# A change to a kernel

A Trainium2 kernel in Tile. Each change is traced through the code before it is run; then its result is given, and at the end why.

## The inputs

From the reference program:

~~~python
kernel_name = 'mk_gnn_preln_d1_gnn_r8_ca77dd'
_drawn_inputs = setup_inputs
def setup_inputs(seed: int=0):
    np.random.seed(seed)
    _w = jnp.asarray
    def _rec_inputs():
        import jax
        import jax.numpy as jnp
        _gk = jax.random.key(seed)
        x = -0.000202 + 1 * jax.random.normal(jax.random.fold_in(_gk, 1), (6250, 128), jnp.float32)
        src = jax.random.randint(jax.random.fold_in(_gk, 2), (200000,), 0, 6250, jnp.int32)
        dst = jnp.minimum((6250 * jax.random.uniform(jax.random.fold_in(_gk, 3), (200000,)) ** 2.0).astype(jnp.int32), 49999)
        _o = jnp.argsort(dst, stable=True)
        src = src[_o]
        dst = dst[_o]
        edge_attr_20 = jax.random.uniform(jax.random.fold_in(_gk, 11), (200000, 20), jnp.float32, 0.0, 1)
        edge_weight1 = jax.random.uniform(jax.random.fold_in(_gk, 13), (200000, 1), jnp.float32, 0.0, 1)
        return (x, src, dst, edge_attr_20, edge_weight1)
    x, src, dst, edge_attr_20, edge_weight1 = _rec_inputs()
    def _L0_gnn_setup():
        import jax, jax.numpy as jnp
        import numpy as np
        N_ATOMS = 6250
        N_PAIRS = 200000
        F = 128
        NF = 128
        RBF = 20
        LOG2 = float(np.log(2.0))
        def shifted_softplus(x):
            return jax.nn.softplus(x) - LOG2
        key = jax.random.key(seed)
        ks = jax.random.split(key, 12)
        inv = lambda n: 1.0 / np.sqrt(n)
        return {'atomic_embedding': jax.random.normal(ks[0], (N_ATOMS, F), jnp.float32), 'pair_indices': jax.random.randint(ks[1], (2, N_PAIRS), 0, N_ATOMS, jnp.int32), 'f_ij': jax.random.uniform(ks[2], (N_PAIRS, RBF), jnp.float32), 'f_ij_cutoff': jax.random.uniform(ks[3], (N_PAIRS, 1), jnp.float32), 'W_in': jax.random.normal(ks[4], (F, NF), jnp.float32) * inv(F), 'W_f1': jax.random.normal(ks[5], (RBF, NF), jnp.float32) * inv(RBF), 'b_f1': jnp.zeros((NF,), jnp.float32), 'W_f2': jax.random.normal(ks[6], (NF, NF), jnp.float32) * inv(NF), 'b_f2': jnp.zeros((NF,), jnp.float32), 'W_o1': jax.random.normal(ks[7], (NF, F), jnp.float32) * inv(NF), 'b_o1': jnp.zeros((F,), jnp.float32), 'W_o2': jax.random.normal(ks[8], (F, F), jnp.float32) * inv(F), 'b_o2': jnp.zeros((F,), jnp.float32)}
    _L0_gnn_all = _L0_gnn_setup()
    _L0_gnn_in = {k: v for k, v in _L0_gnn_all.items() if k in ('W_in', 'W_f1', 'b_f1', 'W_f2', 'b_f2', 'W_o1', 'b_o1', 'W_o2', 'b_o2')}
    del _L0_gnn_all
    return {'x': x, 'src': src, 'dst': dst, 'edge_attr_20': edge_attr_20, 'edge_weight1': edge_weight1, 'L0_gnn_W_in': _L0_gnn_in['W_in'], 'L0_gnn_W_f1': _L0_gnn_in['W_f1'], 'L0_gnn_b_f1': _L0_gnn_in['b_f1'], 'L0_gnn_W_f2': _L0_gnn_in['W_f2'], 'L0_gnn_b_f2': _L0_gnn_in['b_f2'], 'L0_gnn_W_o1': _L0_gnn_in['W_o1'], 'L0_gnn_b_o1': _L0_gnn_in['b_o1'], 'L0_gnn_W_o2': _L0_gnn_in['W_o2'], 'L0_gnn_b_o2': _L0_gnn_in['b_o2']}
def setup_inputs(seed=0):
    import zlib
    import numpy as np
    out = dict(_drawn_inputs(seed))
    spreads = {'L0_gnn_b_f1': (0.0, 0.1),
     'L0_gnn_b_f2': (0.0, 0.1),
     'L0_gnn_b_o1': (0.0, 0.1),
     'L0_gnn_b_o2': (0.0, 0.1)}
    factors = {}
    for name, (base, spread) in spreads.items():
        noise = np.random.default_rng([zlib.crc32(name.encode()), seed]).standard_normal(out[name].shape)
        drawn = base * np.exp(spread * noise) if base else spread * noise
        out[name] = jnp.asarray(drawn.astype(out[name].dtype))
    for name, factor in factors.items():
        out[name] = (out[name] * factor).astype(out[name].dtype)
    return out
~~~

## The kernel

This version passes the check below. Parts that the changes do not touch are left out, as marked.

~~~python
from contextlib import ExitStack
import concourse.bass as bass
import concourse.tile as tile
from concourse import mybir
from concourse._compat import with_exitstack
F32 = mybir.dt.float32
BF16 = mybir.dt.bfloat16
I32 = mybir.dt.int32
I16 = mybir.dt.int16
F16 = mybir.dt.float16
AF = mybir.ActivationFunctionType
ALU = mybir.AluOpType
AX = mybir.AxisListType
PSUM = bass.MemoryType.PSUM
DRAM = bass.MemoryType.DRAM
SP = mybir.EngineType.SP
EPS = 1e-5
P = 128
SC = 1024
SEG = 512
GRP = 16
CAP = 32
BCAP = 16
OVC = 128
SLOTS = GRP * BCAP + OVC
MP0 = 2
MPGAPS = (2,)
MPEND = 1
RND = 8
RLAST = 2
RKQ = 8
ULAG = 7
AT = {
    "pm": (1, "D2"), "rem1": (2, "DM"), "rem2": (2, "DR"), "ext": (2, "AX"), "p0": (3, "PE2"), "p1": (3, "PE2"),
    "p2": (4, "PE1"), "p3": (4, "PE1"), "o0": (4, "A0"), "o1": (4, "A0"), "o2": (5, "L"), "o3": (5, "A0"), "rg0": (4, "A1"), "rg1": (5, "A1"),
    "over_pe": (1, "PE1"), "over_out": (1, "PE1"), "over_idx": (5, "DM"), "over_dg": (6, "L"), "over_row": (6, "PE2"),
    "over_eq": (1, "D0"), "over_sum": (8, "PE2"), "over_copy": (1, "A0"), "over_ji": (2, "DM"), "over_int": (3, "AX"),
# ... lines 38 to 44 stand in the diff
    "l_ji": (1, "DM"), "l_int": (4, "L"),
}
UCLASS = 0
LSHIFT = 0
MAGIC = 12582912.0
BIG = 1024
SW = 16
LEARLY = 12
LLAG = 12
LASTLAG = 5
LCAP = 7
# ... lines 56 to 62 stand in the diff
HB = 64
NR = 3 * WIN
NACC = 4
# ... lines 66 to 72 stand in the diff
             wo2, consts, ident, cmap, out, n_edges):
    nc = tc.nc
    N = out.shape[0]
    NP = x.shape[0]
    NB, RB, BE = fB.shape
    EP = NB * BE
    KF = 6 * RB
    K1 = KF + 3
    FE = RB * BE // P
    NSC = EP // SC
    HALF = NSC // 2
    spread = big(NSC)
    NCH = -(-n_edges // P)
    NQ = -(-NCH // 4)
    NPT = NP // P
    groups = node_groups(NP)
    tgroups = [(g * 512, min(4, (NP - g * 512) // P)) for g in range(-(-NP // 512))]
    NG = len(groups)
    caps = base_caps(NP, NSC)
    ACC_R = NP + P
    GN = NP // GRP
    ZR = 10 if ACC_R % 10 == 0 else 1
    ZEARLY = 3
    K1_END, K2_END, K3_END = 0, 16, 100
    Z2, Z3 = range(ZR), range(14, 14 + 3 * ZR, 3)
    mpq = sorted_quads(NQ)
    mpi = {q: n for n, q in enumerate(mpq)}
    rounds = unit_rounds(mpq)
    uslots = unit_slots(rounds)
    units = {i for us in uslots for i in us}
    mbufs = [max(len(qs) + sum(q > qs[-1] and q + 4 <= us[2 * j + 1] for q in mpq) for qs, us in zip(rounds, uslots))
             for j in range(2)]
    splain = [q for q in range(NQ) if q not in mpi]
    plain = {q: n for n, q in enumerate(splain)}
    NS = len(splain)
    SR = -(-NS // 2)
    LB, LE = listed(NS) if spread else (0, 0)
    CE = min(128, EP // P) if spread else EP // P
    CB = min(4 * NS + 64, EP // P) if spread else 0
# ... lines 112 to 127 left out
    cp = ctx.enter_context(tc.tile_pool(name="cp", bufs=1))
# ... lines 129 to 131 left out
    ld = edge.enter_context(tc.tile_pool(name="ld", bufs=3))
    wk = edge.enter_context(tc.tile_pool(name="wk", bufs=2))
    sp_ = edge.enter_context(tc.tile_pool(name="sp", bufs=4))
    ps = edge.enter_context(tc.tile_pool(name="ps", bufs=2, space=PSUM))
# ... lines 136 to 145 left out
    fmax = cp.tile([P, NB], F32, name="fmax")
# ... lines 147 to 149 left out
    fst = {}
# ... lines 151 to 230 left out
    def prep_norm(g):
# ... lines 232 to 238 left out
        xn = wk.tile([P, 2, P], F32, tag="rm", name="xn", bufs=1)
        for t in range(T):
            nc.vector.tensor_scalar(xn[:, t], pst["x", g][:, t], pst[g]["mv"][:, t, 0:1], rs[:, t:t + 1],
                                    op0=ALU.subtract, op1=ALU.mult)
# ... lines 243 to 251 left out
        h = wk.tile([P, 2, P], F32, tag="h", name="h", bufs=1)
        nc.scalar.activation(h[:, :T], pst[g]["hps"][:, :T], AF.Relu)
        pst[g]["h"] = h
    def prep_mm(g):
        T = groups[g][1]
        xps = ps.tile([P, 4, P], F32, tag="B", name="xps", bufs=4)
        for t in range(T):
            nc.tensor.matmul(xps[:, t, :], pst[g]["h"][:, t, :], win_sb, start=True, stop=True)
        pst[g]["xs"] = xps
    def prep_x1(g):
        T = groups[g][1]
        x3 = wk.tile([P, 2, 3, P], BF16, tag="x3", name="x3", bufs=1)
        nc.scalar.copy(x3[:, :T, 0], pst[g]["xs"][:, :T])
        pst[g]["x3"] = x3
    def prep_rm(g):
        T = groups[g][1]
        rm = wk.tile([P, 2, P], F32, tag="rm", name="rm", bufs=1)
        nc.vector.tensor_tensor(rm[:, :T], pst[g]["xs"][:, :T], pst[g]["x3"][:, :T, 0], op=ALU.subtract)
        pst[g]["rm"] = rm
    def prep_x2(g):
        T = groups[g][1]
        nc.scalar.copy(pst[g]["x3"][:, :T, 1], pst[g]["rm"][:, :T])
    def prep_x3(g):
        o, T = groups[g]
        w = T * P
        x3 = pst[g]["x3"]
        nc.vector.tensor_tensor(x3[:, :T, 2], pst[g]["rm"][:, :T], x3[:, :T, 1], op=ALU.subtract)
        tab_write(g)
    def tab_write(g):
        o, T = groups[g]
        nc.sync.dma_start(tab[o * 3:(o + T * P) * 3, :].rearrange("(p t k) f -> p t k f", t=T, k=3),
                          pst[g]["x3"][:, :T])
        del pst[g]
    def fb_load(b):
        t_ = ld.tile([P, FE], F32, tag="fb", name="fb", bufs=2)
        nc.sync.dma_start(t_, fB[b].rearrange("r e -> (r e)").rearrange("(p e) -> p e", p=P))
        fst[b] = {"f": t_}
# ... lines 289 to 308 stand in the diff
        pp, hh, nh = s % HALF, s // HALF, min(SC, NQ * SEG - s * SC) // SEG
        top = caps[s]
        u = s % 2
        if u == 0:
            late["rb"] = ld.tile([P, 2, SEG], BF16, tag="rb", name="rb", bufs=2)
        rb, ft = late["rb"], fts[s // 2 % len(fts)]
        if s < 2 or u == 0:
            c = 1 if s < 2 else 2
            n = min(c * SC, NQ * SEG - s * SC)
            b, o = s * SC // BE, s * SC % BE
            for g, m in FPARTS:
                nc.sync.dma_start(ft[g * RB:(g + m) * RB, u * SC:u * SC + n],
                                  fsd[b, :m].rearrange("g (r e) -> (g r) e", r=RB)[:, o:o + n])
            for j in range(2):
                nc.sync.dma_start(rb[j * HB:(j + 1) * HB, u:u + c], reld[s:s + c, j * SEG:(j + 1) * SEG].unsqueeze(0)
                                  .to_broadcast([HB, c, SEG]))
        wn = ld.tile([P, 2, P], BF16, tag="wn", name="wn")
        m = SEG // seg_of(s)
        _, regs = nc.values_load_multi_w_load_instructions(
            base_3[pp:pp + 1, hh, 0:m * nh], engines=[SP], min_val=0, max_val=3 * top,
            skip_runtime_bounds_check_because="three times a place clamped on the chip to [0, top]")
        for k in range(m * nh):
            j, c = divmod(k, m)
            nc.sync.dma_start(wn[j * HB:j * HB + NR, c, :], tab[bass.ds(regs[k], NR), :])
        loads[s] = (ft[:, u * SC:(u + 1) * SC], rb[:, u], wn)
    def s1_pe(q):
        ft = loads[q // 2][0]
        j = q % 2
        z = ps.tile([P, 512], F32, tag="A", name="z", bufs=4)
        nc.tensor.matmul(z, ws, ft[:K1, j * SEG:(j + 1) * SEG], start=True, stop=True)
        st.setdefault(q, {})["z"] = z
    def s1_exp(q):
        a = wk.tile([P, 512], F32, tag="e", name="a", bufs=3)
        nc.scalar.activation(a, st[q]["z"], AF.Exp)
        st[q]["a"] = a
    def s1_ln(q):
        a = st[q]["a"]
        nc.scalar.activation(a, a, AF.Ln, bias=half, scale=0.5)
    def s1_oh(q):
        if q % 2 == 0:
            rb = loads[q // 2][1]
            oh = wk.tile([P, 512], BF16, tag="oh", name="oh")
            v = slice(0, min(2, NQ - q) * HB)
            nc.vector.tensor_scalar(oh[v], rb[v], rowid[v], None, op0=ALU.is_equal)
            late["oh"] = oh
        st[q]["oh"] = late["oh"]
    sbs = {}
    def sb_load(k):
        n = min(2, NS - 2 * k) * SEG
        t_ = ld.tile([P, 2 * SEG], I16, tag="sb", name="sb", bufs=4)
        nc.sync.dma_start(t_[:, :n], src16[k:k + 1, :n].to_broadcast([P, n]))
        sbs[k] = t_
    def plainq(q):
        return q not in mpi and not LB <= plain[q] < LE
    def s1_eq(q):
        if not plainq(q):
            return
        n = plain[q]
# ... lines 367 to 373 stand in the diff
                                    v[:, 2 * b * P:2 * (b + 1) * P].rearrange("p (i t) -> p t i", t=2),
                                    srcT_sb[:, n * 4 + 2 * b:n * 4 + 2 * b + 2].unsqueeze(2).to_broadcast([P, 2, P]),
                                    op=ALU.is_equal)
        st[q]["eq"] = eq
    lst = {}
    def l_base(w):
        return ACC_R + P * (NW - 1 - w)
    def l_eq(k):
        n = 2 * k
        eq = wk.tile([P, 4, P, 2], BF16, tag="eql", name="eql", bufs=2)
        nc.vector.tensor_tensor(eq, sbs.pop(k).rearrange("p (b i t) -> p b i t", b=4, t=2),
                                srcT_sb[:, n * 4:n * 4 + 8].rearrange("p (b t) -> p b t", t=2).unsqueeze(2)
                                .to_broadcast([P, 4, P, 2]), op=ALU.is_equal)
        lst["eq", k] = eq
    def l_count(g):
        t = ps.tile([P, 512], F32, tag="B", name="lcnt", bufs=4)
        for k in range(2):
            eq = lst.pop(("eq", 2 * g + k))
            for c in range(8):
                nc.tensor.matmul(t[:, 8 * k + c:8 * k + c + 1], eq[:, c // 2, :, c % 2], wgtb, start=True, stop=True)
        lst["cnt", g] = t
    def l_dup(w, g):
        if g == 0:
            lst["dup", w] = sp_.tile([P, 4 * SW], F32, tag="ldup", name="ldup", bufs=2)
        gg = (LB + SW * w) // 4 + g
        nc.vector.tensor_scalar(lst["dup", w][:, 16 * g:16 * g + 16], lst.pop(("cnt", gg))[:, :16], wgt2, None,
                                op0=ALU.is_ge)
    def l_scan(w):
        n = 4 * wsize[w]
        dup = lst["dup", w][:, :n]
        j = sp_.tile([P, 4 * SW], F32, tag="lj", name="lj", bufs=1)[:, :n]
        nc.vector.tensor_tensor_scan(j, dup, dup, 0.0, op0=ALU.add, op1=ALU.max)
        jd = sp_.tile([P, 4 * SW], BF16, tag="ljd", name="ljd", bufs=1)[:, :n]
        nc.vector.tensor_tensor(jd, j, dup, op=ALU.mult)
        tot = sp_.tile([P, 1], BF16, tag="ltot", name="ltot", bufs=1)
        nc.vector.tensor_copy(tot, j[:, n - 1:])
        lst["j", w], lst["jd", w], lst["tot", w] = j, jd, tot
    def l_before(w):
        t = ps.tile([P, 512], F32, tag="B", name="lpre", bufs=4)
        nc.tensor.matmul(t[:, 0:1], tri, lst.pop(("tot", w)), start=True, stop=True)
        lst["pre", w] = t
    def l_index(w):
        n0 = 4 * (LB + SW * w)
        n = 4 * wsize[w]
        dup, j, pre = lst.pop(("dup", w))[:, :n], lst.pop(("j", w)), lst.pop(("pre", w))[:, 0:1]
# ... lines 419 to 423 left out
        nc.vector.tensor_scalar(bad, row, float(P), None, op0=ALU.is_gt)
        nc.vector.scalar_tensor_tensor(bad, j, float(LCAP), bad, op0=ALU.is_gt, op1=ALU.max)
        nc.vector.tensor_scalar(row, row, float(l_base(w) - 1), None, op0=ALU.add)
        nc.vector.scalar_tensor_tensor(j, row, trash, bad, op0=ALU.subtract, op1=ALU.mult)
        nc.vector.tensor_tensor(row, row, j, op=ALU.subtract)
# ... lines 429 to 433 left out
    def l_id(w):
        n0 = 4 * (LB + SW * w)
        jd = lst.pop(("jd", w))
# ... lines 437 to 444 left out
        nc.vector.tensor_tensor(two[:, :, 1], own, two[:, :, 0], op=ALU.subtract)
        lst["two", w] = two
    def l_place(w):
        t = ps.tile([P, 512], F32, tag="B", name="lid", bufs=4)
        oh, two = lst.pop(("oh", w)), lst.pop(("two", w))
# ... lines 450 to 453 left out
    def l_take(w):
        nc.vector.tensor_reduce(idl[:, w:w + 1], lst.pop(("lid", w))[:, 0:2], axis=AX.X, op=ALU.add)
# ... lines 456 to 461 left out
    def l_start(j):
        mp["L", j] = {"so": idl[:, j:j + 1]}
    def l_dg(j):
        dg = wk.tile([P, P], F32, tag="ldg", name="ldg", bufs=1)
        nc.scalar.mul(dg, idt, idl[:, j:j + 1])
        mp["L", j]["dg"] = dg
    def l_same(j):
        eq = wk.tile([P, P], F32, tag="leq", name="leq", bufs=1)
        nc.vector.tensor_scalar(eq, mp["L", j].pop("row")[:, :P], idl[:, j:j + 1], None, op0=ALU.is_equal)
        mp["L", j]["eq"] = eq
    def l_sum(j):
        t = ps.tile([P, 512], F32, tag="B", name="lsum", bufs=4)
        for k in range(NACC):
            nc.tensor.matmul(t[:, :P], mp["L", j]["eq"], lst["m", j][:, k], start=(k == 0), stop=(k == NACC - 1))
        nc.tensor.matmul(t[:, P:P + 1], mp["L", j]["eq"], wgt, start=True, stop=True)
        mp["L", j]["sum"] = t
    def l_copy(j):
        s = sp_.tile([P, 132], F32, tag="os", name="os", bufs=6)
        nc.scalar.copy(s[:, :P + 1], mp["L", j].pop("sum")[:, :P + 1])
        mp["L", j]["os"] = s
    def l_ji(j):
        jd = sp_.tile([P, 2], F32, tag="ojd", name="ojd", bufs=5)
        nc.vector.tensor_scalar(jd[:, 0:1], idl[:, j:j + 1], trash, None, op0=ALU.subtract)
        nc.vector.scalar_tensor_tensor(jd[:, 1:2], mp["L", j]["os"][:, P:P + 1], wgt2, jd[:, 0:1], op0=ALU.is_lt,
                                       op1=ALU.mult)
        mp["L", j]["jd"] = jd
# ... lines 488 to 492 left out
        xg = ps.tile([P, 4, P], F32, tag="A", name="xg", bufs=4)
        W = ps.tile([P, 4, P], F32, tag="A", name="W", bufs=4)
# ... lines 495 to 506 left out
    def s2_copy(q):
        xc = wk.tile([P, 4, P], F32, tag="xc", name="xc")
        for c in range(4):
            nc.scalar.mul(xc[:, c, :], st[q]["xg"][:, c, :], late["c", q // CQ][:, 4 * (q % CQ) + c:4 * (q % CQ) + c + 1])
# ... lines 511 to 520 left out
    def s3_pe(q):
# ... lines 522 to 525 left out
        for h in range(2):
            pp = ps.tile([P, 2, 256], F32, tag="B", name="pp", bufs=4)
            for c in range(2):
                k = 2 * h + c
                nc.tensor.matmul(pp[:, c, :129], st[q]["eq"][:, k, :], m[:, k, :129], start=True, stop=True)
            st[q]["p"].append(pp)
    def s3_copy(q, h):
# ... lines 533 to 536 left out
        nc.scalar.copy(st[q]["s"][:, 2 * h:2 * h + 2, :129], st[q]["p"][h][:, :, :129])
    def s3_idx(q):
# ... lines 539 to 543 left out
        if late.get("jg") != g:
            late["jg"] = g
            late["jd"] = sp_.tile([P, 16], F32, tag="jd", name="jd", bufs=2)
            n16 = min(16, 4 * NS - 16 * g)
            nc.vector.tensor_scalar(late["jd"][:, :n16], srcT_sb[:, 16 * g:16 * g + n16], trash, None,
                                    op0=ALU.subtract)
        k = 4 * (plain[q] % 4)
        jd = late["jd"][:, k:k + 4]
# ... lines 552 to 570 left out
    def scatter(s, ji, rows=ACC_R):
        k = acc_of(sc_n[0])
        sc_n[0] += 1
        nc.gpsimd.indirect_dma_start(out=accs[k][:rows, :], out_offset=bass.IndirectOffsetOnAxis(ap=ji, axis=0), in_=s,
                                     in_offset=None, compute_op=ALU.add)
    rk = {}
    mp = {}
    def rank_group(r):
# ... lines 579 to 582 left out
        nc.vector.tensor_scalar(srcf[:, :nc4], srcT_sb[:, o:o + nc4], float(GN // 2), None, op0=ALU.subtract)
# ... lines 584 to 586 left out
        nc.vector.tensor_scalar(cnt, cnt, MAGIC, MAGIC, op0=ALU.add, op1=ALU.subtract)
# ... lines 588 to 592 left out
    def rank_local(r):
# ... lines 594 to 597 left out
        nc.scalar.copy(ext[:, :nc4, 2], rk[r]["cnt"])
# ... lines 599 to 619 left out
    def rank_own(r):
        n = rk[r]["n"]
        rank = wk.tile([P, 4 * RKQ], F32, tag="rank", name="rank", bufs=1)[:, :n]
        nc.vector.tensor_reduce(rank, rk[r]["ps"][:, :n * GRP].rearrange("p (x g) -> p x g", g=GRP), axis=AX.X,
# ... lines 624 to 631 left out
    def rank_slot(r):
# ... lines 633 to 639 left out
        nc.vector.scalar_tensor_tensor(tn, po, float(BIG + GRP * BCAP), a, op0=ALU.add, op1=ALU.subtract)
        nc.vector.tensor_tensor(tn, tn, ov, op=ALU.mult)
        nc.vector.tensor_tensor(a, a, tn, op=ALU.add)
        nc.vector.scalar_tensor_tensor(tn, po, float(OVC), ov, op0=ALU.is_ge, op1=ALU.mult)
        pos = wk.tile([P, 4 * RKQ], F32, tag="pos", name="pos")
        nc.vector.scalar_tensor_tensor(pos[:, :n], tn, 4096.0, a, op0=ALU.mult, op1=ALU.add)
        o = 4 * (NS + RKQ * r)
        nc.vector.tensor_copy(dropT[:, o:o + n], tn)
        rk[r] = {"pos": pos, "ext": rk[r]["ext"]}
    def perm_oh(q):
        r, j = divmod(mpi[q], RKQ)
        pm = pg.tile([P, 4, SLOTS], BF16, tag="pm", name="pm")
        for c in range(4):
            nc.vector.tensor_scalar(pm[:, c], iotp, rk[r]["pos"][:, 4 * j + c:4 * j + c + 1], None,
                                    op0=ALU.is_equal)
        mp.setdefault(q, {})["pm"] = pm
    def high(t):
        return t.bitcast(BF16)[:, :, 1::2]
    def part_new(q):
        mp.setdefault(q, {})["pt"] = pg.tile([P, 4, MW], F32, tag="pt", name="pt")
        return mp[q]["pt"]
    def part_rem(q, k):
        pt = mp[q]["pt"]
        a = pt[:, :, (k - 1) * P:k * P]
        nc.vector.tensor_tensor(pt[:, :, k * P:(k + 1) * P], a, high(a), op=ALU.subtract)
        if k == 2:
            del st[q]
    def part_ext(q):
        r, j = divmod(mpi[q], RKQ)
        nc.scalar.copy(mp[q]["pt"][:, :, 3 * P:MW], rk[r]["ext"][:, 4 * j:4 * j + 4])
    def permute(q, k):
        h, s = divmod(k, 2)
        t = ps.tile([P, 512], F32, tag="B", name="pq", bufs=4)
        for c in (2 * h, 2 * h + 1):
            nc.tensor.matmul(t[:, :MW], mp[q]["pm"][:, c, s * P:(s + 1) * P], high(mp[q]["pt"][:, c:c + 1, :MW])[:, 0],
                             start=(c == 2 * h), stop=(c == 2 * h + 1))
        mp[q]["q", k] = t
# ... lines 677 to 683 stand in the diff
        for j in range(2):
            if h == 0:
                mp[q]["ms", j] = wk.tile([P, 2, MW], BF16, tag=f"ms{j}", name="mst", bufs=mbufs[j])
            nc.sync.dma_start(mp[q]["ms", j][h::2].rearrange("p s f -> p (s f)"),
                              sg[j * HB:(j + 1) * HB].rearrange("p s f -> p (s f)"))
    def over_pe(q):
        qs = mpq[mpi[q] // 2 * 2:mpi[q] + 1]
        t = ps.tile([P, 512], F32, tag="B", name="po", bufs=4)
        for p in qs:
            for c in range(4):
                nc.tensor.matmul(t[:, :PW], mp[p]["pm"][:, c, GRP * BCAP:], high(mp[p]["pt"][:, c:c + 1, :PW])[:, 0],
                                 start=(p == qs[0] and c == 0), stop=(p == q and c == 3))
        mp[q]["po"] = t
    def over_out(q):
        nc.scalar.copy(mos[mpi[q] // 2 % 2][:, :PW], mp[q].pop("po")[:, :PW])
    def over_idx(q):
        mo = mos[mpi[q] // 2 % 2]
        so = sp_.tile([P, 1], F32, tag="ovs", name="ovs", bufs=5)
        nc.vector.scalar_tensor_tensor(so, mo[:, PW - 1:PW], float(GN), mo[:, PW - 2:PW - 1], op0=ALU.mult, op1=ALU.add)
        mp[q]["so"] = so
    def over_dg(q):
        jd = sp_.tile([P, 2], F32, tag="ojd", name="ojd", bufs=5)
        nc.scalar.activation(jd[:, 0:1], mp[q]["so"], AF.Identity, bias=off)
        mp[q]["jd"] = jd
    def over_row(q):
        t = ps.tile([P, 512], F32, tag="B", name="orow", bufs=4)
        if q in mpi:
            mo = mos[mpi[q] // 2 % 2]
            for k in range(2):
                nc.tensor.matmul(t[:, :P], mo[:, PW - 2 + k:PW - 1 + k].to_broadcast([P, P]), unit2[:, k],
                                 start=(k == 0), stop=(k == 1))
        else:
            nc.tensor.matmul(t[:, :P], onesf, mp[q]["dg"], start=True, stop=True)
        mp[q]["row"] = t
    def over_eq(q):
        eq = wk.tile([P, P], BF16, tag="oeq", name="oeq", bufs=1)
        nc.vector.tensor_scalar(eq, mp[q].pop("row")[:, :P], mp[q]["so"], None, op0=ALU.is_equal)
        mp[q]["eq"] = eq
    def over_sum(q):
        t = ps.tile([P, 512], F32, tag="B", name="osum", bufs=4)
        mo = mos[mpi[q] // 2 % 2]
        nc.tensor.matmul(t[:, :P + 4], mp[q]["eq"], mo[:, 2 * P:], start=True, stop=False)
        nc.tensor.matmul(t[:, :P], mp[q]["eq"], mo[:, P:2 * P], start=False, stop=False)
        nc.tensor.matmul(t[:, :P], mp[q]["eq"], mo[:, :P], start=False, stop=True)
        mp[q]["sum"] = t
    def over_copy(q):
        s = sp_.tile([P, 132], F32, tag="os", name="os", bufs=6)
        nc.scalar.copy(s[:, :P + 4], mp[q].pop("sum")[:, :P + 4])
# ... lines 732 to 769 left out
    def unit_evac(r, s):
        for g, t in enumerate(un.pop((r, s))):
# ... lines 772 to 777 left out
    def s3_scatter(q):
# ... lines 779 to 787 left out
        del st[q]
    idx = {}
    late = {}
# ... lines 791 to 794 left out
    def c_load(b):
# ... lines 796 to 798 left out
        late["c", b] = t_
    def src_cols(a, b):
        t_ = wk.tile([P, b - a], I32, tag="lm", name="srci", bufs=2)
        nc.sync.dma_start(t_, srcT[:, a:b])
        late["srci", a] = t_
    def src_narrow(a, b, eng):
        eng.tensor_copy(srcT_sb[:, a:b], late["srci", a])
    def src_rows(tag, cast_tag):
        src_i = pg.tile([SR, SC], I32, tag=tag, name="src_i")
        nc.sync.dma_start(src_i, srci[:SR, :])
        late["src_i"] = src_i, cast_tag
    def src_cast(eng):
        src_i, tag = late.pop("src_i")
# ... lines 812 to 814 left out
    with tc.manual_schedule():
# ... lines 816 to 846 left out
        nc.vector.memset(onesb, 1.0)
        def split3(dst, src, rows, c0, tag):
            p = wk.tile([rows, 3, P], BF16, tag="e", name=f"{tag}_parts", bufs=3)
            r = wk.tile([rows, P], F32, tag="xc", name=f"{tag}_rem")
            nc.vector.tensor_copy(p[:, 0], src)
            nc.vector.tensor_tensor(r, src, p[:, 0], op=ALU.subtract)
            nc.vector.tensor_copy(p[:, 1], r)
            nc.vector.tensor_tensor(p[:, 2], r, p[:, 1], op=ALU.subtract)
            nc.vector.tensor_scalar(dst, p[:, 0], con[:rows, c0:c0 + 1], None, op0=ALU.mult)
            for k in range(1, 3):
                nc.vector.scalar_tensor_tensor(dst, p[:, k], con[:rows, c0 + k:c0 + k + 1], dst, op0=ALU.mult,
                                               op1=ALU.add)
        def rel(s, lo, hi, tag, pool=wk, **kw):
            dst_sb = idx[s, lo]
            we = seg_of(s * HALF)
            k0, k1 = lo // we, hi // we
            b_ = base_i[:, s, k0:k1]
            nc.vector.tensor_scalar(b_, dst_sb[:, ::we], con[:HALF, 5 + s:6 + s], 0.0, op0=ALU.min, op1=ALU.max)
            nc.vector.tensor_scalar(base_3[:, s, k0:k1], b_, 3.0, None, op0=ALU.mult)
            rel_f = wk.tile([HALF, hi - lo], F32, tag="f3", name="rel_f", bufs=2)
            nc.vector.tensor_tensor(
                rel_f.rearrange("p (h e) -> p h e", e=we), dst_sb.rearrange("p (h e) -> p h e", e=we),
                b_.unsqueeze(2).to_broadcast([HALF, k1 - k0, we]), op=ALU.subtract)
            rel_b = pool.tile([HALF, hi - lo], BF16, tag=tag, name="rel_b", **kw)
            nc.vector.tensor_scalar(rel_b, rel_f, 255.0, None, op0=ALU.min)
            nc.sync.dma_start(reld[s * HALF:(s + 1) * HALF, lo:hi], rel_b)
            return rel_f
        def rel_ext(k, rel_f):
            nc.vector.tensor_reduce(ext[:, k:k + 1], rel_f, axis=AX.X, op=ALU.max)
            nc.vector.tensor_reduce(ext[:, 3 + k:4 + k], rel_f, axis=AX.X, op=ALU.min)
        prep_stat(0)
        prep_rs0(0)
        fb_1(0)
        prep_norm(0)
        prep_tp(0)
        fb_2(0)
# ... lines 883 to 889 stand in the diff
        prep_rm(0)
        prep_x2(0)
        prep_x3(0)
        src_cast(nc.gpsimd)
        ws = cp.tile([K1, P], BF16, name="ws")
        split3(ws, w1f, K1, 7, "w1")
        load_sc(0)
        b2p = cp.tile([P, P], BF16, name="b2p")
        split3(b2p, bf, P, 10, "b2")
        b2rep = cp.tile([P, 4, P], BF16, name="b2rep")
        nc.gpsimd.tensor_copy(b2rep, b2p.unsqueeze(1).to_broadcast([P, 4, P]))
        for j in range(ZEARLY, ZR):
            zero_piece(nc.gpsimd, 0, j)
        ms = []
        for i in range(2):
            m_ = cp.tile([P, 4, 132], F32, name=f"m{i}")
            nc.vector.tensor_copy(m_[:, :, 128:129], wgt.unsqueeze(1).to_broadcast([P, 4, 1]))
            ms.append(m_)
        idl = cp.tile([P, max(NW, 1)], F32, name="idl")
        iotl = cp.tile([P, P + LCAP], F16, name="iotl")
        def consts_late():
            nc.vector.memset(dropT, 0.0)
            for ext_ in exts:
                nc.vector.memset(ext_, 0.0)
            nc.vector.tensor_scalar(tri, iot[:, :P], lane, None, op0=ALU.is_gt)
            nc.vector.tensor_scalar(trib, iot[:, :P], lane, float(BIG), op0=ALU.is_equal, op1=ALU.mult)
# ... lines 916 to 922 stand in the diff
            nc.vector.tensor_scalar(unit2[:, 1], iot[:, :P], lane, float(GN), op0=ALU.is_equal, op1=ALU.mult)
            for mo_ in mos:
                nc.vector.tensor_copy(mo_[:, PW:PW + 1], wgt)
            nc.vector.tensor_scalar(iotl, iotw[:, GN // 2:GN // 2 + P + LCAP], float(LCAP - 1), None, op0=ALU.subtract)
        sb_load(0)
        if NQ > 2:
            load_sc(1)
            gate = cp.tile([1, 1], BF16, name="gate")
            nc.gpsimd.tensor_copy(gate, loads[1][2][0:1, 0, 0:1])
        for j in range(ZR):
            zero_piece(nc.gpsimd, 1, j)
        if NB > 1:
            fb_load(1)
        hooks = {}
        def at(i, point, fn, *a):
            hooks.setdefault((i, point), []).append((fn, a))
        def put(name, base, fn, *a, busy=()):
            d, point = AT[name]
            i = max(clear(base + d, busy) if busy else base + d, 0)
            at(i, point, fn, *a)
            return i
        def run(i, point):
            for fn, a in hooks.pop((i, point), []):
                fn(*a)
        at(6 if spread else 0, "D2", rel_ext, 0, rel0)
        at(5 if spread else 0, "D2", consts_later)
        if CE < EP // P:
            w = (CE + 4 * NS) // 2
            for i, a, b in ((8, CE, w), (10, w, 4 * NS), (13, CB, EP // P)):
                at(i, "L", src_cols, a, b)
                at(i + 4, "D2", src_narrow, a, b, nc.vector)
        for b in range(1, -(-NQ // CQ)):
            at(CQ * b - CQ // 2, "L", c_load, b)
        def half_load(k):
            t_ = wk.tile([HALF, SEG], I32, tag="lm", name="half", bufs=2)
            nc.sync.dma_start(t_, dstr[HALF:2 * HALF, k * SEG:(k + 1) * SEG])
            idx[1, k * SEG] = t_
        def half_piece(k):
            lo, hi = k * SEG, (k + 1) * SEG
            rel_ext(1 + k, rel(1, lo, hi, "x3", bufs=1))
        for k in range(2):
            at(HALF_AT + 8 * k if spread else 0, "L", half_load, k)
            at(HALF_AT + 8 * k + 3 if spread else 0, "D2", half_piece, k)
        for j in range(ZR):
            at(Z2[j] if spread else 0, "L", zero_piece, nc.sync, 2, j)
        for j in range(ZR):
            at(Z3[j] if spread else 0, "L", zero_piece, nc.sync, 3, j)
        for g in range(1, NG):
            if not spread:
                xt_load(g)
                for fn in (prep_stat, prep_rs0, prep_norm, prep_tp, prep_relu, prep_mm, prep_x1, prep_rm, prep_x2,
                           prep_x3):
                    fn(g)
                continue
            t0 = prep_start(g)
            at(t0 - 3, "L", xt_load, g)
            put("stat", t0, prep_stat, g)
            put("rs0", t0, prep_rs0, g)
            put("norm", t0, prep_norm, g)
            put("tp", t0, prep_tp, g)
            put("relu", t0, prep_relu, g)
            put("mm", t0, prep_mm, g)
            put("x1", t0, prep_x1, g)
            put("rm", t0, prep_rm, g)
            put("x2", t0, prep_x2, g)
            put("x3", t0, prep_x3, g)
        for b in range(1, NB):
            t0 = 2
            if b > 1:
# ... lines 992 to 994 left out
                at(max(6, t0 - 6), "L", fb_load, b)
            if b > 1:
                at(max(8, t0 + AT["fmax"][0]), AT["fmax"][1], fb_max, b)
            else:
                at(7, "D2", fb_max, b)
            put("f1", t0, fb_1, b)
            put("f2", t0, fb_2, b)
            put("f3", t0, fb_3, b)
            put("f4", t0, fb_4, b)
        busy = units | {prep_start(g) + k for g in range(1, NG) for k in range(5)}
        mid = clear(NQ // 2, busy, 2) - 6 if spread else 0
# ... lines 1006 to 1010 left out
        def late_bias():
            nc.vector.tensor_scalar(nbo1, bo1_sb, -1.0, None, op0=ALU.mult)
            bb = wk.tile([P, 1, P], F32, tag="rm", name="bb", bufs=1)
# ... lines 1014 to 1016 left out
            late["bps"] = bps
        def late_add():
            nc.vector.tensor_tensor(bo2b, bo2b, late["bps"][:, 0], op=ALU.add)
        def bound_abs():
            t_ = wk.tile([K1, P], F32, tag="h", name="wabs", bufs=1)
            nc.scalar.activation(t_, w1f, AF.Abs)
            v_ = wk.tile([K1, P], F32, tag="rm", name="wsel", bufs=1)
            nc.vector.tensor_copy(v_, con[:K1, 15:16].to_broadcast([K1, P]))
            late["wabs"] = t_, v_
        def bound_sum():
            t_ = ps.tile([P, 512], F32, tag="B", name="gps", bufs=4)
            nc.tensor.matmul(t_[:, :P], late["wabs"][1], late["wabs"][0], start=True, stop=True)
            late["gps"] = t_
        def bound_max():
            nc.vector.tensor_reduce(zcol[:, 0:1], late["gps"][:, :P], axis=AX.X, op=ALU.max)
        def large_own():
            nc.vector.tensor_reduce(zcol[:, 1:2], fmax, axis=AX.X, op=ALU.max)
            nc.vector.scalar_tensor_tensor(zcol[:, 1:2], zcol[:, 1:2], 1.0, zcol[:, 0:1], op0=ALU.max, op1=ALU.mult)
            nc.vector.tensor_scalar(zcol[:, 2:3], zcol[:, 1:2], ZMAX, None, op0=ALU.is_gt)
        def large_any():
            t_ = ps.tile([P, 512], F32, tag="B", name="lps", bufs=4)
            nc.tensor.matmul(t_[:, 0:1], onesf, zcol[:, 2:3], start=True, stop=True)
            late["lps"] = t_
        def large_all():
            nc.vector.tensor_scalar(zcol[:, 3:4], late["lps"][:, 0:1], 0.0, None, op0=ALU.is_gt)
        def r0_load(g):
            o, T = tgroups[g]
            t_ = ld.tile([P, 4, P], F32, tag="fb", name="r0t", bufs=2)
# ... lines 1045 to 1056 left out
        def x_load(k):
            tag, n = (("pt", 3), ("pt", 3), ("pm", 2), ("pm", 2))[k]
            t_ = pg.tile([P, MW, 4] if tag == "pt" else [P, 4, 2 * P], F32, tag=tag, name="xl")
# ... lines 1060 to 1073 left out
        if spread:
            k = clear(mid + 9, busy, 2)
            at(k - 1, "D2", bound_abs)
            at(k, "PE2", bound_sum)
            at(k + 1, "D0", bound_max)
            k = clear(NQ - 1, busy, 2)
            at(k - 1, "D2", large_own)
            at(k, "PE2", large_any)
            at(k + 1, "D0", large_all)
        else:
            for fn in (bound_abs, bound_sum, bound_max):
                at(0, "D0", fn)
            for fn in (large_own, large_any, large_all):
                at(NQ + 1, "D0", fn)
        at(mid, "L", late_loads)
        at(mid + 6 if spread else 0, "PE2", late_bias)
        at(mid + 7 if spread else 0, "D0", late_add)
        xl = {}
        for k in range(4):
            at(mpq[-1] + 7 + k, "L", x_load, k)
        for g in range(10, len(tgroups)):
            at(max(NQ + 1, mpq[-1] + 11), "L", x_last, g)
        for g in range(len(tgroups)):
            at(mpq[-1] + (10 if g < 10 else 7) + g, "D2", x_bias, g)
        r0_at = 0
        for g in range(len(tgroups)):
            i = clear(max(r0_at + 1, ret_at + 12), units)
            r0_at = i
            at(i - 2, "L", r0_load, g)
            at(i, "PE2", r0_tp, g)
            at(i + 1, "D0", r0_add, g)
        for r in range(1 if min(2, NQ) and spread else 0, -(-len(mpq) // RKQ)):
# ... lines 1106 to 1118 left out
        for k in range(1, -(-NS // 2)):
            if not LB <= 2 * k < LE:
                at(max(0, splain[2 * k] - 4), "L", sb_load, k)
        for w in range(NW):
            for g in range(wsize[w] // 4):
# ... lines 1124 to 1127 left out
                for k in range(2):
                    kk = (LB + SW * w + 4 * g) // 2 + k
                    at(max(0, i + k - 2), "L", sb_load, kk)
# ... lines 1131 to 1141 left out
            at(i, "L", l_start, w)
            put("l_dg", i, l_dg, w)
            at(i, "PE2", over_row, ("L", w))
            put("l_same", i, l_same, w)
            k = clear(i + AT["l_sum"][0], units)
            at(k - 1, "L", l_load, w)
# ... lines 1148 to 1150 left out
            k = put("l_int", k, over_int, ("L", w))
            at(k, "S", over_scatter, ("L", w))
        if LE:
            for k in range(NACC):
                at(LZERO[k], "L", zero_list, k)
        for q in mpq:
# ... lines 1157 to 1160 left out
            if q + 4 in units:
# ... lines 1162 to 1165 left out
                for h in range(2):
                    at(q + 4, "L", regroup, q, h)
# ... lines 1168 to 1198 left out
        first = min(2, NQ) if spread else 0
# ... lines 1200 to 1231 left out
        for i in range(max(NQ + 7, last + 22, r0_end + 2, lend + 24)):
            if i % 2 == 0 and i // 2 + 2 <= (NQ - 1) // 2:
                load_sc(i // 2 + 2)
            run(i, "L")
            run(i, "D0")
# ... lines 1237 to 1261 left out
            run(i, "A1")
            if first <= i - 1 < NQ:
                s2_copy(i - 1)
            run(i, "AX")
# ... lines 1266 to 1270 left out
            run(i, "DR")
# ... lines 1272 to 1279 left out
            run(i, "A2")
            run(i, "D2")
# ... lines 1282 to 1289 left out
    nc.vector.tensor_reduce(dmax, dropT, axis=AX.X, op=ALU.max)
# ... lines 1291 to 1293 left out
    fps = ps.tile([1, 8], F32, tag="A", name="fps", bufs=4)
# ... lines 1295 to 1297 left out
    nc.vector.tensor_reduce(flag1, fps[:, 0:7], axis=AX.X, op=ALU.max)
# ... lines 1299 to 1304 left out
    with tc.For_i(0, redo, 1):
# ... lines 1306 to 1313 left out
        with tc.For_i(0, trips, 1) as ci:
# ... lines 1315 to 1325 left out
            _, (cr,) = nc.values_load_multi_w_load_instructions(
                cm, engines=[SP], min_val=0, max_val=EP // P - 1,
                skip_runtime_bounds_check_because="a column of the table")
            nc.sync.dma_start(xcol, dropd[:, bass.ds(cr, 1)])
            sb = wk.tile([P, P], I32, bufs=1, tag="oeq", name="fsb")
            nc.sync.dma_start(sb, srcr.rearrange("s e -> (s e)")[bass.ds(ci * P, P)].unsqueeze(0).to_broadcast([P, P]))
            ft = wk.tile([P, P], BF16, tag="oh", name="fft")
            nc.vector.memset(ft[96:P, :], 1.0)
            fsel = fsd.rearrange("b g (r e) -> b (g r) e", r=RB)
            for g, m in FPARTS:
                nc.sync.dma_start(ft[g * RB:(g + m) * RB, :], fsel[bass.ds(ci // (BE // P), 1), :m * RB,
                                                                   bass.ds((ci % (BE // P)) * P, P)]
                                  .rearrange("o m e -> (o m) e"))
            x3 = wk.tile([P, 3, P], BF16, tag="pt", name="fx3")
            nc.gpsimd.indirect_dma_start(out=x3.rearrange("p k f -> p (k f)"), out_offset=None,
                                         in_=tab.rearrange("(n k) f -> n (k f)", k=3),
                                         in_offset=bass.IndirectOffsetOnAxis(ap=dcol[:, 0:1], axis=0))
            ok = wk.tile([P, 4], F32, bufs=1, tag="ok", name="ok")
            nc.vector.tensor_scalar(ok[:, 0:1], rcol, float(WIN), None, op0=ALU.is_ge)
            nc.vector.tensor_scalar(ok[:, 1:2], rcol, 0.0, None, op0=ALU.is_lt)
            nc.vector.tensor_tensor(ok[:, 2:3], ok[:, 0:1], ok[:, 1:2], op=ALU.add)
            nc.vector.tensor_tensor(ok[:, 2:3], ok[:, 2:3], zcol[:, 3:4], op=ALU.max)
            nc.vector.scalar_tensor_tensor(ok[:, 3:4], ok[:, 2:3], xcol, ccol, op0=ALU.max, op1=ALU.mult)
            xw = wk.tile([P, P], F32, bufs=1, tag="rm", name="fxw")
            nc.vector.tensor_tensor(xw, x3[:, 0], x3[:, 1], op=ALU.add)
            nc.vector.tensor_tensor(xw, xw, x3[:, 2], op=ALU.add)
            z = ps.tile([P, P], F32, tag="A", name="fz", bufs=4)
            nc.tensor.matmul(z, ws, ft[:K1, :], start=True, stop=True)
            e = wk.tile([P, P], F32, tag="a", name="fe")
            nc.scalar.activation(e, z, AF.Abs)
            nc.scalar.activation(e, e, AF.Exp, scale=-1.0)
            nc.scalar.activation(e, e, AF.Ln, bias=half, scale=0.5)
            a = wk.tile([P, P], F32, tag="a", name="fa")
            nc.vector.scalar_tensor_tensor(a, z, 0.0, e, op0=ALU.max, op1=ALU.add)
            W = ps.tile([P, P], F32, tag="A", name="fW", bufs=4)
            nc.tensor.matmul(W, onesb[HB:], b2rep[HB:, 0, :], start=True, stop=False)
            nc.tensor.matmul(W, a, w2, start=False, stop=True)
# ... lines 1363 to 1369 stand in the diff
            s = wk.tile([P, P], F32, bufs=1, tag="dg", name="fs")
            nc.scalar.copy(s, pp[:, :P])
            dlt = wk.tile([P, 2], F32, bufs=1, tag="dlt", name="dlt")
            nc.vector.tensor_scalar(dlt[:, 0:1], scol, trash, None, op0=ALU.subtract)
            nc.vector.scalar_tensor_tensor(dlt[:, 1:2], pp[:, 128:129], wgt2, dlt[:, 0:1], op0=ALU.is_lt, op1=ALU.mult)
            ji = wk.tile([P, 1], I32, bufs=1, tag="fji", name="fji")
            nc.vector.tensor_scalar(ji, dlt[:, 1:2], trash, None, op0=ALU.add)
            nc.gpsimd.indirect_dma_start(out=accs[1][:, :], out_offset=bass.IndirectOffsetOnAxis(ap=ji[:, 0:1], axis=0),
                                         in_=s, in_offset=None, compute_op=ALU.add)
    edge.close()
    la = ctx.enter_context(tc.tile_pool(name="la", bufs=TAIL_AHEAD + 2))
    tk = ctx.enter_context(tc.tile_pool(name="tk", bufs=3))
    pt = ctx.enter_context(tc.tile_pool(name="pt", bufs=2, space=PSUM))
    with tc.manual_schedule():
        tl = {}
        tails = [(o, min(T, 2), g, 0) for g, (o, T) in enumerate(tgroups[:1])]
        tails += [(o + 2 * P, T - 2, g, 2) for g, (o, T) in enumerate(tgroups[:1]) if T > 2]
        SPLIT = len(tails)
        tails += [(o, T, g, 0) for g, (o, T) in enumerate(tgroups)][1:]
        TG = len(tails)
        WARM = min(SPLIT + 1, TG)
        def t_load(g, k):
            o, T = tails[g][:2]
            t_ = la.tile([P, 4, P], F32, tag=f"a{k}", name="ta_in")
            eng = nc.scalar if g < SPLIT and (g + k) % 2 == 0 else nc.sync
            eng.dma_start(wide(t_[:, :T], T), rows(accs[k], o, T))
            tl.setdefault(g, {})[k] = t_
        def t_sum1(g):
            T = tails[g][1]
            a2 = tl[g][2]
            eng = nc.vector if g < SPLIT else nc.gpsimd
            eng.tensor_tensor(a2[:, :T], a2[:, :T], tl[g][3][:, :T], op=ALU.add)
        def t_sum2(g):
            T = tails[g][1]
            a1 = tl[g][1]
            eng = nc.vector if g < SPLIT or (g - SPLIT) % 2 == 0 else nc.gpsimd
            eng.tensor_tensor(a1[:, :T], a1[:, :T], tl[g][2][:, :T], op=ALU.add)
# ... lines 1407 to 1418 left out
        def t_cp(g):
            o, T = tails[g][:2]
            oT = tk.tile([P, 4, P], F32, tag="oT", name="oT")
            if g < WARM:
                nc.scalar.copy(oT[:, :T], tl[g]["tp"][:, :T])
# ... lines 1424 to 1454 left out
        def t_out(g):
# ... lines 1456 to 1472 left out
            del tl[g]
# ... lines 1474 to 1538 left out
def prep_start(g):
    busy = unit_its(sorted_quads(4 * PREP_GAP * (g + 8)))
    return clear(7 + PREP_GAP * (g - 1), busy, 2) - 1
# ... lines 1542 to 1561 left out
    be = 4 * SC
# ... lines 1563 to 1633 left out
~~~

## The check

Each version is built for the chip and then run in the instruction-level simulator with its race detector on. The run must end, and the outputs must be finite and agree with the reference within bounds. A version can fail by a data race, a semaphore race, a deadlock, NaN or inf, wrong values, a read of memory that it has not written, or a refusal by the build. The simulator fills memory that was never written with NaN and refuses most reads of bytes that still belong to an earlier tile. Tile gives a tile its slot at its first write; tiles of one tag take their slots in the order in which the code first writes them, while other ready work may be reordered; a deadlock over slots is found when the kernel is built. The race detector takes semaphore waits and drains, with what follows from them, as order. Queue order serves between TensorE's matmuls and transposes, except in the row-tile case below; on another engine it does not order a compute instruction's write after an earlier compute instruction's read, whatever the distance. It also counts as data races, when nothing orders them, two engines on one PSUM bank and 32-partition quadrant, reads included; two matmuls from different row tiles of one tiling mode into one bank and quadrant; and two Pool instructions in which different Q7 cores both read or both write the same 16 partitions, the cores being counted from each operand's start partition. A wait on an engine's compute instruction covers its earlier compute instructions. Most reads of SBUF or PSUM bytes last written under another tensor's name are refused, padding included.

## Change 1, to the kernel above

~~~diff
--- before.py
+++ after.py
@@ -38,7 +38,7 @@
     "so0": (-4, "D2"), "so1": (-2, "D2"), "so2": (-1, "DR"), "evac": (1, "DM"), "unit": (0, "PE2"), "rk_group": (-6, "DR"),
     "rk_local": (-2, "D2"), "rk_count": (-5, "PE2"), "rk_own": (-4, "D0"), "rk_over": (-2, "PE2"), "rk_slot": (-1, "D1"),
     "stat": (-1, "DR"), "rs0": (0, "AX"), "norm": (0, "D2"), "tp": (1, "PE2"), "relu": (2, "AE"), "mm": (2, "PE1"),
-    "x1": (3, "L"), "rm": (3, "D0"), "x2": (3, "A2"), "x3": (4, "DR"), "fmax": (-4, "D2"), "f1": (0, "A1"),
+    "x1": (3, "L"), "rm": (3, "D0"), "x2": (3, "A2"), "x3": (4, "DR"), "fmax": (3, "D2"), "f1": (0, "A1"),
     "f2": (0, "D2"), "f3": (1, "A2"), "f4": (1, "D2"), "l_eq": (1, "DM"), "l_count": (2, "PE2"), "l_dup": (1, "D0"),
     "l_scan": (1, "D1"), "l_before": (1, "PE2"), "l_index": (1, "D0"), "l_id": (2, "DR"), "l_place": (4, "PE2"),
     "l_take": (1, "D0"), "l_dg": (0, "AE"), "l_same": (1, "D0"), "l_sum": (1, "PE2"), "l_copy": (1, "L"),
@@ -56,7 +56,7 @@
 LZERO = (9, 11, 13, 41)
 PW = 387
 MW = 388
-PREP_GAP = 9
+PREP_GAP = 15
 TAIL_AHEAD = 6
 WIN = 21
 WSEG = 256
@@ -66,7 +66,7 @@
 FPARTS = ((0, 3), (3, 2), (5, 1))
 CQ = 16
 EARLY_N = 256
-ZMAX = 60.0
+ZMAX = 59.5
 HALF_AT = 64
 @with_exitstack
 def tile_gnn(ctx: ExitStack, tc: tile.TileContext, x, fB, cT, srcT, srcr, srci, dstr, win_, wf1, wf2, bias, bo1c, wo1,
@@ -289,20 +289,19 @@
     def fb_1(b):
         f3 = wk.tile([P, 3, FE], BF16, tag="f3", name="f3", bufs=2)
         nc.scalar.copy(f3[:, 0], fst[b]["f"])
-        fst[b]["f3"] = f3
+        fst[b]["f3"] = late["f3", b] = f3
     def fb_max(b):
-        nc.vector.tensor_reduce(fmax[:, b:b + 1], fst[b]["f"] if b in fst else late["fb"], axis=AX.X, op=ALU.max, apply_absolute_value=True)
+        nc.vector.tensor_reduce(fmax[:, b:b + 1], late["f3", b][:, 0], axis=AX.X, op=ALU.max, apply_absolute_value=True)
     def fb_2(b):
-        fr = wk.tile([P, FE], F32, tag="fr", name="fr", bufs=1)
-        nc.vector.tensor_tensor(fr, fst[b]["f"], fst[b]["f3"][:, 0], op=ALU.subtract)
-        fst[b]["fr"] = fr
+        fr = fst[b]["f"]
+        nc.vector.tensor_tensor(fr, fr, fst[b]["f3"][:, 0], op=ALU.subtract)
     def fb_3(b):
-        nc.scalar.copy(fst[b]["f3"][:, 1], fst[b]["fr"])
+        nc.scalar.copy(fst[b]["f3"][:, 1], fst[b]["f"])
     def fb_4(b):
         f3 = fst[b]["f3"]
-        nc.vector.tensor_tensor(f3[:, 2], fst[b]["fr"], f3[:, 1], op=ALU.subtract)
+        nc.vector.tensor_tensor(f3[:, 2], fst[b]["f"], f3[:, 1], op=ALU.subtract)
         nc.sync.dma_start(fsd[b].rearrange("g (p e) -> p g e", p=P), f3)
-        late["fb"] = fst.pop(b)["f"]
+        del fst[b]
     def seg_of(s):
         return SEG if spread and s < HALF else WSEG
     def load_sc(s):
@@ -367,7 +366,7 @@
         if n < min(LB, NP // SEG):
             eq = accT[:, n * SEG:(n + 1) * SEG].rearrange("p (c f) -> p c f", c=4)
         else:
-            eq = wk.tile([P, 4, P], F32, tag="eq", name="eq", bufs=3)
+            eq = wk.tile([P, 4, P], F32, tag="eq", name="eq", bufs=4)
         v = sbs[n // 2][:, n % 2 * SEG:(n % 2 + 1) * SEG]
         for b in range(2):
             nc.vector.tensor_tensor(eq[:, 2 * b:2 * b + 2],
@@ -677,7 +676,7 @@
     def perm_out(q, k):
         h, s = divmod(k, 2)
         if s == 0:
-            mp[q]["sg", h] = wk.tile([P, 2, MW], BF16, tag="eq", name="sg", bufs=3)
+            mp[q]["sg", h] = wk.tile([P, 2, MW], BF16, tag="eq", name="sg", bufs=4)
         nc.scalar.copy(mp[q]["sg", h][:, s], mp[q].pop(("q", k))[:, :MW])
     def regroup(q, h):
         sg = mp[q].pop(("sg", h))
@@ -883,7 +882,6 @@
         prep_relu(0)
         prep_mm(0)
         fb_3(0)
-        fb0 = fst[0]["f"]
         fb_4(0)
         rel0 = rel(0, 0, SC, "pt", pool=pg)
         prep_x1(0)
@@ -916,7 +914,7 @@
             nc.vector.tensor_tensor(trib, trib, tri, op=ALU.add)
             nc.vector.tensor_scalar(iotp, iot, float(BIG), None, op0=ALU.add)
         def consts_later():
-            nc.vector.tensor_reduce(fmax[:, 0:1], fb0, axis=AX.X, op=ALU.max, apply_absolute_value=True)
+            fb_max(0)
             nc.vector.memset(onesf, 1.0)
             nc.vector.tensor_copy(wgtb, wgt)
             nc.vector.tensor_scalar(unit2[:, 0], iot[:, :P], lane, None, op0=ALU.is_equal)
@@ -1363,7 +1361,7 @@
             m = wk.tile([P, 132], F32, tag="xc", name="fm")
             nc.vector.tensor_copy(m[:, 128:129], wgt)
             nc.vector.scalar_tensor_tensor(m[:, :P], W, ok[:, 3:4], xw, op0=ALU.mult, op1=ALU.mult)
-            eq = wk.tile([P, P], F32, tag="eq", name="feq", bufs=3)
+            eq = wk.tile([P, P], F32, tag="eq", name="feq", bufs=4)
             nc.vector.tensor_tensor(eq, sb, scol.to_broadcast([P, P]), op=ALU.is_equal)
             pp = ps.tile([P, 132], F32, tag="B", name="fpp", bufs=4)
             nc.tensor.matmul(pp[:, :129], eq, m[:, :129], start=True, stop=True)
~~~

### Trace

1. The diff, hunk by hunk.
   - `AT["fmax"]` goes from (-4, "D2") to (3, "D2"), moving the Vector reduction into `fmax`.
   - `PREP_GAP` goes from 9 to 15: hook times of the node groups, and tags "rm", "x3", "h" and `tab`.
   - `ZMAX` goes from 60.0 to 59.5: the compare in `large_own`.
   - `fb_1` also stores the tile as `late["f3", b]`, and `fb_max` reads its plane 0 in bf16. Tag "f3" has bufs=2.
   - `fb_2`, `fb_3` and `fb_4` lose tag "fr". The remainder is made in place in the "fb" tile.
   - Tag "eq" goes to 4 slots at all three sites.
   - `fb0` is dropped, and `consts_later` calls `fb_max(0)`.

2. Space. "fr" was `[P, FE]` F32. `K1 = KF + 3` with `KF = 6 * RB`, and 20 edge attributes give RB = 20. The printed `be = 4 * SC` gives BE = 4096. So FE = 20*4096/128 = 640, and "fr" took 2560 bytes per partition. One more "eq" slot is 4*128*4 = 2048 bytes. The pool shrinks by 512 bytes, so space closes.

3. In-place remainder. `nc.vector.tensor_tensor(fr, fr, fst[b]["f3"][:, 0], op=ALU.subtract)` reads and writes the same F32 addresses at the same step. It has two SBUF tensor inputs, both starting at partition 0. The Scalar read of the old "f" in `fb_1` produces `f3[:, 0]`, which this instruction also reads, so the true dependency orders the overwrite. `fb_3` and `fb_4` then read the remainder under the name "fb", written by `fb_2`. The three bf16 planes hold the same values as before. This closes.

4. The maximum from rounded data. Could plane 0 understate the largest feature and miss the large-value path? Rounding to bf16 changes a value by at most about 2^-8 of itself, 0.39 %. The limit falls by 60/59.5 = 1.0084, 0.84 %, which covers it. A trigger at 59.5 only sends more work to the exact path. Values close.

5. "eq" slots. The sites in `s1_eq`, `perm_out` and the redo loop all say bufs=4, so the counts agree. More slots cannot add a wait over this tag.

6. `PREP_GAP`. `prep_start(g)` is about 7 + 15(g-1) - 1. A 256-node group comes every 15 iterations. NQ is ceil(1563/4) = 391, so the rate reaches about 256*391/15 = 6673 nodes over the run against 6250. The destinations grow as the square of the position, so the table runs ahead of the mean window in the middle. The bounds in `caps[s]` come from `base_caps`, whose lines are left out, so no fault can be read from the printed lines.
   Tag "x3" with bufs=1 is shared with `half_piece` at 67 and 75. The group near 68 writes x3 at about 71 and finishes at 72, and the next comes near 81. Each use ends before the next begins.

7. Lifetime of the "f3" tiles, which now extends to `fb_max`. The first writes of this tag in the printed prologue are:
   - `fb_1(0)`: `nc.scalar.copy(f3[:, 0], fst[b]["f"])`, f3(0), first slot.
   - `rel(0, 0, SC, "pt", pool=pg)`: `rel_f = wk.tile([HALF, hi - lo], F32, tag="f3", name="rel_f", bufs=2)`, second slot.
   
   The second tile is kept as `rel0`, and `at(6 if spread else 0, "D2", rel_ext, 0, rel0)` reads it. In the spread schedule it stays live until iteration 6.

8. When is f3(0) released? Before the change its last readers were `fb_4(0)` and the store to `fsd[0]`, both in the prologue. The old maximum read `fb0`, a tile of tag "fb". Now `consts_later` runs `fb_max(0)`, which reads `late["f3", 0][:, 0]`. It is hooked by `at(5 if spread else 0, "D2", consts_later)`. So f3(0) is live until iteration 5, point D2.

9. When is the third tile of the tag needed? For b = 1 the code sets `t0 = 2`, and the left-out lines are under `if b > 1`. `put("f1", t0, fb_1, b)` with `"f1": (0, "A1")` places `fb_1(1)` at iteration 2, point A1. Its Scalar copy is the first write of f3(1) and needs a slot. At that point:
   - slot 1: f3(0), last read at iteration 5, D2.
   - slot 2: rel_f, last read at iteration 6, D2.
   
   Both are held by later instructions.

10. Is the later reader able to run anyway? The region is `with tc.manual_schedule():`, so the placement by hooks is the order on each engine. At iteration 2, D2, `put("f2", t0, fb_2, b)` gives a Vector subtract that reads `f3(1)[:, 0]`. It waits for the Scalar copy of `fb_1(1)`. The Vector reduction of `fb_max(0)` stands behind it at iteration 5. The Trainium skill gives VectorE's queue as strict FIFO in its PSUM page. The cycle is: Scalar copy into f3(1) waits for the release of f3(0); that waits for the Vector reduction at iteration 5; that stands behind the Vector subtract at iteration 2; that waits for the Scalar copy.

11. Does the spread case apply? `big` is left out. NSC is about 196, with `HALF_AT = 64` and the listing and half-table work laid out over hundreds of iterations, which is the case those constants serve. If spread were false, both reads would fall at iteration 0 and the cycle would vanish. With 391 quads, spread is by far the likelier reading.

12. Later blocks. For b > 1 f3(b) is held from t0 to t0+3, and the `rel_f` tiles of `half_piece` are read within their own call. f3(1) is read at iteration 7, when `rel0` has already been read at iteration 6 and its slot can serve block 2, whose maximum is at 8 or later. No second cycle shows there; only the start has three live tiles over two slots.

13. Weighing. Arithmetic, space, the in-place update and "eq" close. The fault is the moved read in `consts_later`, which keeps f3(0) alive past the first write of f3(1) while `rel0` holds the other slot. It depends on no timing, only on the written order, and a build that allocates slots should find it before any simulation. The forecast is a deadlock over the slots of tag "f3". What doubt remains lies in the unseen `big` and in how strictly the manual schedule keeps its order.

Verdict before the run: it deadlocks (chance of passing: 10 in 100).

### Result

The version deadlocked.

~~~text
DeadlockException: Deadlock detected!
Tile f3_463 (needed by I-464, InstTensorCopy from kernel.py::291) is waiting for a slot of tag 'f3' (without tag= or offset=, a tile's tag is its name) of pool 'wk' (bufs=2); all of that tag's slots are held by f3_166, rel_f_190.
Tile W_522 (needed by I-523, InstMatmult from kernel.py::495) is waiting for a slot of tag 'A' of pool 'ps' (bufs=4); all of that tag's slots are held by W_472, xg_471, z_458, z_478.
If the tiles on a line above must be live at the same time, raise bufs= for their tag or give some of them another tag.
  line 1628, in kernel: with tile.TileContext(nc) as tc:
~~~

## Trying a fix

Steps 7 to 10 found this fault. In the message, f3_463 is the tile of fb_1(1), and f3_166 and rel_f_190 are the prologue tiles holding both slots of tag f3. The tag A line, with W_522, likely follows from that stall. The read in fb_max(0) must precede fb_1(1).

~~~diff
--- before.py
+++ after.py
@@ -915,5 +915,4 @@
             nc.vector.tensor_scalar(iotp, iot, float(BIG), None, op0=ALU.add)
         def consts_later():
-            fb_max(0)
             nc.vector.memset(onesf, 1.0)
             nc.vector.tensor_copy(wgtb, wgt)
@@ -944,4 +943,5 @@
                 fn(*a)
         at(6 if spread else 0, "D2", rel_ext, 0, rel0)
+        at(1 if spread else 0, "D2", fb_max, 0)
         at(5 if spread else 0, "D2", consts_later)
         if CE < EP // P:
~~~

At iteration 1, D2, the reduction precedes the Scalar copy of fb_1(1) at iteration 2, A1. That copy takes the slot of f3(0) while rel0 keeps the other until iteration 6. The read of f3(1) ends at iteration 7, after rel0 has freed its slot at iteration 6. No slot or byte is added, which a third slot of 4096 bytes would need. The remaining risk is PREP_GAP = 15 with the left-out base_caps, or a second fault that the deadlock hid. Chance of passing: 82 in 100.

The patched version passed the check.

The run confirms that no slot deadlock or hidden second fault remains for the check; the patched version was not run on a chip. The patch cures the fault. It gives up only the later place of block 0's maximum. The cause's "must precede fb_1(1)" is too strong: reading `rel0` before iteration 2 would also free a slot, as would a third slot if space allows.

## Why change 1 failed

A tile's slot passes on only after its last use, so a first write never gets a slot when every slot of its tag is held by a tile whose last use waits, by the order of an engine's instructions or through data, for that write. The rule comes from how tiles of one tag share `bufs` slots, here two. Before the change the reduction read `fb0`, a tile of tag "fb", so `f3(0)` was free after `fb_4(0)` and its store.

On a chip. The build stops while the instructions are being ordered, so no program exists and nothing reaches a chip.

The trace in hindsight. The forecast was right. Steps 7 to 10 decided it. Step 6 leans on left-out `base_caps` and `clear`. Step 11 leans on left-out `big`; the deadlock and the repair's effect fit its spread reading. Step 12 does not place the `fb_1` of block 2, whose `t0` is left out, and "whose maximum is at 8 or later" does not date it. The patched version keeps the in-place remainder, the bf16 maximum with `ZMAX` 59.5, `PREP_GAP` 15 and four "eq" slots, so together they pass this check; no run tested one of them alone.

To carry over. When a change gives a tile a later reader, list the first writes of its tag between the tile's write and the new read, and compare the tiles live together with `bufs`. Where they are more than `bufs`, ask whether the last uses that would free a slot wait for the write that needs it. Include tiles other helpers place in the same tag, such as `rel_f` here.
